# Moving the high half of the expert-weight split from GpSimd to ScalarE, with the weight-preparation handshake rearranged around it

A Trainium2 kernel in raw Bass, reviewed for correctness before it was run.

## The reference

~~~python
import numpy as np
import jax
import jax.numpy as jnp
def _softmax(x, axis=-1):
    return jax.nn.softmax(x, axis=axis)
def _gelu(x):
    return jax.nn.gelu(x, approximate=True)
def _silu(x):
    return jax.nn.silu(x)
def _sigmoid(x):
    return jax.nn.sigmoid(x)
def _layernorm(x, axis=-1, eps=1e-05):
    m = jnp.mean(x, axis=axis, keepdims=True)
    v = jnp.var(x, axis=axis, keepdims=True)
    return (x - m) / jnp.sqrt(v + eps)
def _scatter_add(tgt, idx, src, axis=0):
    return tgt.at[idx].add(src)
def _segment_sum(src, seg, n):
    return jax.ops.segment_sum(src, seg, n)
kernel_name = 'mk_adaln_ffn_d1_seqx_r4_70ee34'
def setup_inputs(seed: int=0):
    np.random.seed(seed)
    _w = jnp.asarray
    def _rec_inputs():
        import jax
        import jax.numpy as jnp
        _rk = jax.random.key(seed)
        x = -0.000125 + 0.9999 * jax.random.normal(jax.random.fold_in(_rk, 1), (64, 64, 512), jnp.float32)
        _lenS = 64 - jax.random.randint(jax.random.fold_in(_rk, 7), (64,), 0, max(1, 64 // 4) + 1, jnp.int32)
        _lenS2 = 64 - jax.random.randint(jax.random.fold_in(_rk, 8), (64,), 0, max(1, 64 // 4) + 1, jnp.int32)
        itok_B_0_7 = jax.random.randint(jax.random.fold_in(_rk, 11), (64,), 0, 8, jnp.int32)
        fside_8xS_0 = -0.00162727 + 0.0609077 * jax.random.normal(jax.random.fold_in(_rk, 12), (8, 64), jnp.float32)
        return (x, itok_B_0_7, fside_8xS_0)
    x, itok_B_0_7, fside_8xS_0 = _rec_inputs()
    def _L0_cond_setup():
        import jax, jax.numpy as jnp
        import numpy as np
        B, C, T = (64, 64, 512)
        D, N = (64, 8)
        key = jax.random.key(seed)
        k_x, k_s, k_w, k_b = jax.random.split(key, 4)
        scale = 1.0 / np.sqrt(C)
        x = jax.random.normal(k_x, (B, C, T), dtype=jnp.float32)
        subjects = jax.random.randint(k_s, (B,), 0, N, dtype=jnp.int64)
        weights = jax.random.normal(k_w, (N, C, D), dtype=jnp.float32) * scale
        bias = jax.random.normal(k_b, (N, D), dtype=jnp.float32) * scale
        return {'x': x, 'subjects': subjects, 'weights': weights, 'bias': bias}
    _L0_cond_all = _L0_cond_setup()
    _L0_cond_in = {k: v for k, v in _L0_cond_all.items() if k in ('weights',)}
    del _L0_cond_all
    def _L0_ffn_setup():
        import jax, jax.numpy as jnp
        import numpy as np
        NUM_EXPERTS = 16
        TOP_K = 4
        N_GROUP = 4
        TOPK_GROUP = 2
        SCALING = 2.5
        def _route(x, gate_weight, expert_bias):
            logits = x @ gate_weight.T
            scores = jax.nn.sigmoid(logits)
            biased = scores + expert_bias[None, :]
            T = x.shape[0]
            gsz = NUM_EXPERTS // N_GROUP
            grp = biased.reshape(T, N_GROUP, gsz)
            top2, _ = jax.lax.top_k(grp, 2)
            group_scores = top2.sum(-1)
            _, gidx = jax.lax.top_k(group_scores, TOPK_GROUP)
            gmask = jax.nn.one_hot(gidx, N_GROUP, dtype=scores.dtype).sum(1)
            emask = jnp.repeat(gmask, gsz, axis=1)
            masked = jnp.where(emask > 0, biased, -jnp.inf)
            _, sel = jax.lax.top_k(masked, TOP_K)
            w = jnp.take_along_axis(scores, sel, axis=1)
            w = w / (w.sum(-1, keepdims=True) + 1e-20)
            return (w * SCALING, sel)
        def _moe(x, w, sel, gate_proj, up_proj, down_proj):
            cw = (jax.nn.one_hot(sel, NUM_EXPERTS, dtype=x.dtype) * w[..., None]).sum(1)
            def body(acc, inp):
                g, u, d, we = inp
                y = jax.nn.silu(x @ g.T) * (x @ u.T) @ d.T
                return (acc + we[:, None] * y, None)
            out, _ = jax.lax.scan(body, jnp.zeros_like(x), (gate_proj, up_proj, down_proj, cw.T))
            return out
        key = jax.random.key(seed)
        ks = jax.random.split(key, 9)
        B, S, H, I = (2, 256, 512, 256)
        w = lambda k, shape: jax.random.normal(k, shape, jnp.float32) * 0.02
        return {'hidden_states': jax.random.normal(ks[0], (B, S, H), jnp.float32), 'gate_weight': w(ks[1], (NUM_EXPERTS, H)), 'expert_bias': jnp.zeros((NUM_EXPERTS,), jnp.float32), 'gate_proj': w(ks[2], (NUM_EXPERTS, I, H)), 'up_proj': w(ks[3], (NUM_EXPERTS, I, H)), 'down_proj': w(ks[4], (NUM_EXPERTS, H, I)), 'shared_gate': w(ks[5], (I, H)), 'shared_up': w(ks[6], (I, H)), 'shared_down': w(ks[7], (H, I))}
    _L0_ffn_all = _L0_ffn_setup()
    _L0_ffn_in = {k: v for k, v in _L0_ffn_all.items() if k in ('gate_weight', 'expert_bias', 'gate_proj', 'up_proj', 'down_proj', 'shared_gate', 'shared_up', 'shared_down')}
    del _L0_ffn_all
    return {'x': x, 'itok_B_0_7': itok_B_0_7, 'fside_8xS_0': fside_8xS_0, 'L0_cond_weights': _L0_cond_in['weights'], 'L0_ffn_gate_weight': _L0_ffn_in['gate_weight'], 'L0_ffn_expert_bias': _L0_ffn_in['expert_bias'], 'L0_ffn_gate_proj': _L0_ffn_in['gate_proj'], 'L0_ffn_up_proj': _L0_ffn_in['up_proj'], 'L0_ffn_down_proj': _L0_ffn_in['down_proj'], 'L0_ffn_shared_gate': _L0_ffn_in['shared_gate'], 'L0_ffn_shared_up': _L0_ffn_in['shared_up'], 'L0_ffn_shared_down': _L0_ffn_in['shared_down']}
def reference(x, itok_B_0_7, fside_8xS_0, L0_cond_weights, L0_ffn_gate_weight, L0_ffn_expert_bias, L0_ffn_gate_proj, L0_ffn_up_proj, L0_ffn_down_proj, L0_ffn_shared_gate, L0_ffn_shared_up, L0_ffn_shared_down):
    import jax
    import jax.numpy as jnp
    def _L0_cond_ref(x, subjects, weights, bias):
        import jax, jax.numpy as jnp
        import numpy as np
        B, C, T = (64, 64, 512)
        D, N = (64, 8)
        w = weights[subjects]
        b = bias[subjects]
        out = jnp.einsum('bct,bcd->bdt', x, w)
        out = out + b[:, :, None]
        return out
    def _L0_ffn_ref(hidden_states, gate_weight, expert_bias, gate_proj, up_proj, down_proj, shared_gate, shared_up, shared_down):
        import jax, jax.numpy as jnp
        import numpy as np
        NUM_EXPERTS = 16
        TOP_K = 4
        N_GROUP = 4
        TOPK_GROUP = 2
        SCALING = 2.5
        def _route(x, gate_weight, expert_bias):
            logits = x @ gate_weight.T
            scores = jax.nn.sigmoid(logits)
            biased = scores + expert_bias[None, :]
            T = x.shape[0]
            gsz = NUM_EXPERTS // N_GROUP
            grp = biased.reshape(T, N_GROUP, gsz)
            top2, _ = jax.lax.top_k(grp, 2)
            group_scores = top2.sum(-1)
            _, gidx = jax.lax.top_k(group_scores, TOPK_GROUP)
            gmask = jax.nn.one_hot(gidx, N_GROUP, dtype=scores.dtype).sum(1)
            emask = jnp.repeat(gmask, gsz, axis=1)
            masked = jnp.where(emask > 0, biased, -jnp.inf)
            _, sel = jax.lax.top_k(masked, TOP_K)
            w = jnp.take_along_axis(scores, sel, axis=1)
            w = w / (w.sum(-1, keepdims=True) + 1e-20)
            return (w * SCALING, sel)
        def _moe(x, w, sel, gate_proj, up_proj, down_proj):
            cw = (jax.nn.one_hot(sel, NUM_EXPERTS, dtype=x.dtype) * w[..., None]).sum(1)
            def body(acc, inp):
                g, u, d, we = inp
                y = jax.nn.silu(x @ g.T) * (x @ u.T) @ d.T
                return (acc + we[:, None] * y, None)
            out, _ = jax.lax.scan(body, jnp.zeros_like(x), (gate_proj, up_proj, down_proj, cw.T))
            return out
        B, S, H = hidden_states.shape
        x = hidden_states.reshape(-1, H)
        w, sel = _route(x, gate_weight, expert_bias)
        out = _moe(x, w, sel, gate_proj, up_proj, down_proj)
        shared = jax.nn.silu(x @ shared_gate.T) * (x @ shared_up.T) @ shared_down.T
        return (out + shared).reshape(B, S, H)
    x = x + _L0_ffn_ref(_L0_cond_ref(x, itok_B_0_7, L0_cond_weights, fside_8xS_0), L0_ffn_gate_weight, L0_ffn_expert_bias, L0_ffn_gate_proj, L0_ffn_up_proj, L0_ffn_down_proj, L0_ffn_shared_gate, L0_ffn_shared_up, L0_ffn_shared_down)
    return x
_drawn_inputs = setup_inputs
def setup_inputs(seed=0):
    import zlib
    import numpy as np
    out = dict(_drawn_inputs(seed))
    spreads = {'L0_ffn_expert_bias': (0.0, 0.1)}
    factors = {'fside_8xS_0': 6.835}
    for name, (base, spread) in spreads.items():
        noise = np.random.default_rng([zlib.crc32(name.encode()), seed]).standard_normal(out[name].shape)
        drawn = base * np.exp(spread * noise) if base else spread * noise
        out[name] = jnp.asarray(drawn.astype(out[name].dtype))
    for name, factor in factors.items():
        out[name] = (out[name] * factor).astype(out[name].dtype)
    return out
~~~

## The kernel before

This version passed the check below.

~~~python
from contextlib import ExitStack
import concourse.bass as bass
from concourse import mybir
F32 = mybir.dt.float32
F32R = mybir.dt.float32r
I32 = mybir.dt.int32
U32 = mybir.dt.uint32
ALU = mybir.AluOpType
ACT = mybir.ActivationFunctionType
AX = mybir.AxisListType
P = 128
B, C, H = 64, 64, 512
N = B * C
NT = N // P
E, TOPK = 16, 4
NG, GS, TOPG = 4, 4, 2
SCALING = 2.5
I = 256
HK, IK = H // P, I // P
UP = HK * 2 * I
EW = UP + IK * H
NS = 8
NR = (N * TOPK + E * (P - 1)) // P
NRP = NR + NR % 2
RING = 4
BIG = 3.0e38
class Tile:
    def __init__(self, rnd, slot):
        self.rnd, self.slot = rnd, slot
    def __add__(self, d):
        return Tile(self.rnd + (self.slot + d) // RING, (self.slot + d) % RING)
    def done(self, d=0):
        return self.rnd * RING + (self.slot + d)
def tile_at(n):
    return Tile(n // RING, n % RING)
def run_tiles(eng, first, head, rounds, tail, step):
    for n in range(first, first + head):
        step(tile_at(n), n)
    start = first + head
    with eng.Fori(0, rounds) as turn:
        for j in range(RING):
            step(Tile(turn + (start + j) // RING, (start + j) % RING), None)
    for n in range(start + RING * rounds, start + RING * rounds + tail):
        step(tile_at(n), n)
def build(nc, x, itok, fside, cond_w, gate_w, expert_bias, ffn_w, out):
    x_rows = x.rearrange("b c t -> (b c) t")
    h_rows = nc.dram_tensor("h_rows", [N + P, H + E], F32).ap()
    with ExitStack() as ctx:
        def sb(name, shape, dt=F32):
            return ctx.enter_context(nc.sbuf_tensor(name, shape, dt))
        def ps(name):
            return ctx.enter_context(nc.psum_tensor(name, [P, 512], F32))
        def sem(name):
            return ctx.enter_context(nc.semaphore(name))
        ident = sb("ident", [P, P])
        before = sb("before", [P, P])
        ones = sb("ones", [P, P])
        key16 = sb("key16", [P, E])
        iota_lane = sb("iota_lane", [P, P])
        iota_tile = sb("iota_tile", [P, NRP])
        iota_full = sb("iota_full", [P, NT])
        token1 = sb("token1", [P, NT])
        pad_row = sb("pad_row", [P, 1])
        part_no = sb("part_no", [P, 1])
        itok_row = sb("itok_row", [1, B], I32)
        itok8 = sb("itok8", [NS, B], I32)
        subj1h = sb("subj1h", [NS, B])
        fside2 = sb("fside2", [NS, 2 * C])
        bias_tok = sb("bias_tok", [P, NT])
        gate_sb = sb("gate_sb", [P, HK * E])
        ebias = sb("ebias", [P, E])
        raw_w = sb("raw_w", [P, 2 * EW])
        split_w = sb("split_w", [P, 2 * 2 * EW], F32R)
        cond_sb = sb("cond_sb", [P, NS * C])
        x_all = sb("x_all", [P, NT, H])
        cw_ring = sb("cw_ring", [P, RING, P])
        tok_ring = sb("tok_ring", [P, RING, H + E])
        aT = sb("aT", [P, 2, H])
        xT_hi = sb("xT_hi", [P, 2, H], F32R)
        xT_lo = sb("xT_lo", [P, 2, H], F32R)
        silu, hid = aT[:, :, 0:I], aT[:, :, I:2 * I]
        hidT_hi = sb("hidT_hi", [P, 2, I], F32R)
        hidT_lo = sb("hidT_lo", [P, 2, I], F32R)
        y_ring = sb("y_ring", [P, RING, H])
        zeros = y_ring[:].rearrange("p r h -> p (r h)")[:, 0:H + E]
        gidx_s = [sb(f"gidx{s}", [P, 1], U32) for s in range(RING)]
        sidx_s = [sb(f"sidx{s}", [P, 1], U32) for s in range(RING)]
        scores = sb("scores", [P, NT * E])
        passing = [raw_w[:, EW + k * NT * E:EW + (k + 1) * NT * E] for k in range(TOPK + 2)]
        assert (TOPK + 2) * NT * E <= EW and (NR + E + 2) * E <= EW
        biased, t0, chosen = passing[0], passing[1], passing[2:]
        t1 = sb("t1", [P, NT * E])
        mask = sb("mask", [P, NT * E])
        small = [aT[:, k % 2, k // 2 * NT * NG:(k // 2 + 1) * NT * NG] for k in range(6)]
        red = sb("red", [P, NT])
        red2 = sb("red2", [P, NT])
        weights_te = sb("weights_te", [P, NT, E])
        slot_f = sb("slot_f", [P, NT, TOPK])
        slot_i = sb("slot_i", [P, NT * TOPK], I32)
        part_i = sb("part_i", [P, NT * TOPK], I32)
        slot_tile = sb("slot_tile", [P, NT, TOPK])
        slot_lane = sb("slot_lane", [P, NT, TOPK])
        e0 = sb("e0", [P, E])
        e1 = sb("e1", [P, E])
        tiles_e = sb("tiles_e", [P, E])
        used = sb("used", [1, E])
        turn_e = sb("turn_e", [1, E])
        turn_tmp = sb("turn_tmp", [1, E])
        n_used = sb("n_used", [1, 1])
        cmp_te = raw_w[0:1, EW:EW + NR * E]
        cmp_qe = raw_w[0:1, EW + NR * E:EW + (NR + E + 2) * E]
        order_f = sb("order_f", [1, E + 2])
        eid_f = sb("eid_f", [1, NR])
        turn_f = sb("turn_f", [1, NR + 1])
        prep_f = sb("prep_f", [1, NR])
        prep_t = sb("prep_t", [1, NR])
        order = sb("order", [1, E + 2], I32)
        eid = sb("eid", [1, NR], I32)
        turn_i = sb("turn_i", [1, NR + 1], I32)
        woff = sb("woff", [1, NR], I32)
        need = sb("need", [1, NR], I32)
        prep_odd = sb("prep_odd", [1, NR], I32)
        prep = sb("prep", [1, NR], I32)
        lane1h = sb("lane1h", [P, 2, TOPK, P], F32R)
        entry = sb("entry", [P, 2, TOPK, NRP], F32R)
        idx_all = sb("idx_all", [P, NR], U32)
        pad_tmp = sb("pad_tmp", [P, NR])
        psT = [ps(f"psT{i}") for i in range(2)]
        psGU = [ps(f"psGU{i}") for i in range(2)]
        psY = [ps(f"psY{i}") for i in range(2)]
        psH = ps("psH")
        psM = ps("psM")
        consts = sem("consts")
        pool_step = sem("pool_step")
        small_loaded = sem("small_loaded")
        raw_loaded = sem("raw_loaded")
        shared_loaded = sem("shared_loaded")
        hi_split = sem("hi_split")
        split_done = sem("split_done")
        x_in = [sem(f"x_in{s}") for s in range(RING)]
        cond_w_ready = sem("cond_w_ready")
        weights_ready = sem("weights_ready")
        weights_stored = sem("weights_stored")
        xhi_ready = sem("xhi_ready")
        hidhi_ready = sem("hidhi_ready")
        subj_ready = sem("subj_ready")
        bias_ps = sem("bias_ps")
        cond_done = sem("cond_done")
        h_ready = sem("h_ready")
        h_stored = [sem(f"h_stored{s}") for s in range(RING)]
        pads_stored = sem("pads_stored")
        a_xposed = sem("a_xposed")
        a_xT_ready = sem("a_xT_ready")
        logits_done = sem("logits_done")
        scored = sem("scored")
        dve = sem("dve")
        mask_ready = sem("mask_ready")
        prefix_done = sem("prefix_done")
        expert_tab = sem("expert_tab")
        entry_ready = sem("entry_ready")
        table_done = sem("table_done")
        slots_ready = sem("slots_ready")
        h_loaded = [sem(f"h_loaded{s}") for s in range(RING)]
        gathered = [sem(f"gathered{s}") for s in range(RING)]
        out_stored = [sem(f"out_stored{s}") for s in range(RING)]
        scattered = sem("scattered")
        idx_copied = sem("idx_copied")
        pool_clear = sem("pool_clear")
        xposed = sem("xposed")
        xT_ready = sem("xT_ready")
        gu_done = sem("gu_done")
        silu_ready = sem("silu_ready")
        hid_ready = sem("hid_ready")
        hid_xposed = sem("hid_xposed")
        hidT_ready = sem("hidT_ready")
        down_done = sem("down_done")
        y_ready = sem("y_ready")
        SMALL = 8 * 16
        COND = (0, RING, NT // RING - 1, 2)
        SHARED = (0, RING, NT // RING - 2, RING)
        TURNS = (NR - 4) // RING
        ROUTED = (NT, NR - 3 - RING * TURNS, TURNS, 3)
        LAST = NT + NR - 1
        def rows(t, ap):
            return ap[bass.ds(t.done() * P, P), 0:H]
        block = ctx.enter_context(nc.Block())
        @block.sync
        def _(sp):
            sp.dma_start(itok_row[:], itok.unsqueeze(0)).then_inc(small_loaded, 16)
            sp.dma_start(itok8[:], itok.partition_broadcast(NS)).then_inc(small_loaded, 16)
            for half in range(2):
                sp.dma_start(fside2[:, half * C:(half + 1) * C], fside).then_inc(small_loaded, 16)
                sp.dma_start(cond_sb[half * C:(half + 1) * C, :].rearrange("c (n d) -> c n d", d=C),
                             cond_w.rearrange("n c d -> c n d")).then_inc(small_loaded, 16)
            sp.dma_start(gate_sb[:], gate_w).then_inc(small_loaded, 16)
            sp.dma_start(ebias[:], expert_bias.partition_broadcast(P)).then_inc(small_loaded, 16)
            def load_x(t, n):
                if n is None or n >= RING:
                    sp.wait_ge(x_in[t.slot], t.rnd * 16)
                sp.dma_start(x_all[:, bass.ds(t.done(), 1), :].rearrange("p o h -> p (o h)"),
                             rows(t, x_rows)).then_inc(x_in[t.slot], 16)
            for n in range(RING):
                load_x(tile_at(n), n)
            def cond_step(t, n):
                if n is None or n + RING < NT:
                    load_x(t + RING, None if n is None else n + RING)
                elif n + RING == NT:
                    sp.dma_start(raw_w[:, 0:EW], ffn_w[E]).then_inc(shared_loaded, 16)
                sp.wait_ge(h_ready, t.done(1))
                sp.dma_start(rows(t, h_rows), tok_ring[:, t.slot, 0:H]).then_inc(h_stored[t.slot], 16)
            run_tiles(sp, 0, RING, NT // RING - 2, RING, cond_step)
            for s in range(RING):
                sp.wait_ge(h_stored[s], 16 * (NT // RING))
            def load_h(t):
                sp.dma_start(tok_ring[:, t.slot, 0:H], rows(t, h_rows)).then_inc(h_loaded[t.slot], 16)
            sp.wait_ge(a_xposed, NT)
            for n in range(RING - 1):
                load_h(tile_at(n))
            def shared_step(t, n):
                if n is None or n + 3 < NT:
                    if n is None or n > 0:
                        sp.wait_ge(xposed, t.done())
                    load_h(t + 3)
                sp.wait_ge(y_ready, t.done(1))
                sp.dma_start(rows(t, out), y_ring[:, t.slot, :]).then_inc(out_stored[t.slot], 16)
            run_tiles(sp, *SHARED, shared_step)
        @block.gpsimd
        def _(pool):
            count = [0]
            def link(ins):
                count[0] += 1
                ins.then_inc(pool_step, 1)
                pool.wait_ge(pool_step, count[0])
            link(pool.memset(cw_ring[:], 0.0))
            link(pool.memset(zeros, 0.0))
            link(pool.memset(ident[:], 0.0))
            link(pool.memset(ones[:], 1.0))
            link(pool.affine_select(out=ident[:], in_=ident[:], compare_op=ALU.not_equal, fill=1.0,
                                    base=0, pattern=[[-1, P]], channel_multiplier=1))
            link(pool.affine_select(out=before[:], in_=ones[:], compare_op=ALU.is_gt, fill=0.0,
                                    base=0, pattern=[[1, P]], channel_multiplier=-1))
            def iota(t, step, base, per_partition):
                link(pool.iota(t[:], [[step, t.shape[1]]], base=base, channel_multiplier=per_partition,
                               allow_small_or_imprecise_dtypes=True))
            iota(key16, -1, E, 0)
            iota(iota_lane, 1, 0, 0)
            iota(iota_tile, 1, 0, 0)
            iota(iota_full, P, 0, 0)
            iota(token1, P, 1, 1)
            iota(pad_row, 0, N + 1, 1)
            iota(part_no, 0, 0, 1)
            pool.sem_inc(consts, 1)
            pool.dma_start(h_rows[N:N + P, :], zeros).then_inc(pads_stored, 16)
            pool.dma_start(out[N:N + P, :], zeros[:, 0:H]).then_inc(pads_stored, 16)
            pool.wait_ge(small_loaded, SMALL)
            def cond_step(t, n):
                for half in range(2):
                    subject = pool.value_load(itok_row[0:1, bass.ds(t.done() * 2 + half, 1)],
                                              min_val=0, max_val=NS - 1)
                    if half == 0 and (n is None or n >= RING):
                        pool.wait_ge(cond_done, t.done(1 - RING))
                        pool.sem_inc(pool_clear, 1)
                    a, b = half * C, half * C + C
                    pool.tensor_copy(cw_ring[a:b, t.slot, a:b],
                                     cond_sb[a:b, bass.ds(subject * C, C)]).then_inc(cond_w_ready, 1)
            run_tiles(pool, COND[0], COND[1], COND[2], 0, cond_step)
            def split(raw, high, low, turn):
                pool.tensor_copy(high, raw).then_inc(hi_split, 1)
                pool.wait_ge(hi_split, turn + 1)
                pool.tensor_tensor(low, raw, high.bitcast(F32), ALU.subtract).then_inc(split_done, 1)
            def slot_of(turn_mod):
                raw = raw_w[:, bass.ds(turn_mod * EW, EW)]
                return (raw, split_w[:, bass.ds(turn_mod * (2 * EW), EW)],
                        split_w[:, bass.ds(turn_mod * (2 * EW) + EW, EW)])
            def load_raw(turn, turn_mod):
                expert = pool.value_load(order[0:1, bass.ds(turn, 1)], min_val=0, max_val=E - 1)
                pool.dma_start(raw_w[:, bass.ds(turn_mod * EW, EW)],
                               ffn_w[bass.ds(expert, 1), :, :].rearrange("o p w -> (o p) w")
                               ).then_inc(raw_loaded, 16)
            pool.wait_ge(cond_w_ready, 2 * NT)
            pool.wait_ge(shared_loaded, 16)
            split(*slot_of(0), 0)
            pool.wait_ge(expert_tab, 1)
            load_raw(1, 1)
            pool.wait_ge(raw_loaded, 16)
            split(*slot_of(1), 1)
            pool.wait_ge(split_done, 2)
            load_raw(2, 0)
            pool.wait_ge(weights_ready, 1)
            pool.dma_start(h_rows[0:N, H:H + E].rearrange("(c p) e -> p c e", p=P), weights_te[:]
                           ).then_inc(weights_stored, 16)
            pool.wait_ge(weights_stored, 16)
            pool.wait_ge(slots_ready, 1)
            pool.wait_ge(pads_stored, 32)
            for s in range(RING):
                pool.wait_ge(h_stored[s], 16 * (NT // RING))
                pool.wait_ge(out_stored[s], 16 * (NT // RING))
            def copy_idx(dst, t, nth):
                pool.tensor_copy(dst[:], idx_all[:, bass.ds(t.done(-NT), 1)]).then_inc(idx_copied, 1)
                pool.wait_ge(idx_copied, nth)
            def gather(t, nth):
                copy_idx(gidx_s[t.slot], t, nth)
                pool.sem_inc(pool_clear, 1)
                pool.indirect_dma_start(tok_ring[:, t.slot, :], None, h_rows[:, :],
                                        bass.IndirectOffsetOnAxis(gidx_s[t.slot][:], 0)
                                        ).then_inc(gathered[t.slot], 16)
            def scatter(t, n, nth):
                copy_idx(sidx_s[t.slot], t, nth)
                pool.wait_ge(y_ready, t.done(1))
                if n != NT:
                    pool.wait_ge(scattered, t.done(-NT) * 16)
                pool.sem_inc(pool_clear, 1)
                pool.indirect_dma_start(out[:, :], bass.IndirectOffsetOnAxis(sidx_s[t.slot][:], 0),
                                        y_ring[:, t.slot, :], None, compute_op=ALU.add
                                        ).then_inc(scattered, 16)
            pool.wait_ge(xposed, NT)
            for n in range(3):
                gather(tile_at(NT + n), n + 1)
            def routed_step(t, n):
                r = t.done(-NT)
                if n is None or n + 3 <= LAST:
                    if n != NT:
                        pool.wait_ge(hid_ready, t.done())
                    gather(t + 3, r * 2 + (4 if n == NT else 3))
                    nth = r * 2 + 4
                else:
                    nth = 2 * (NR - 3) + 3 + (n - (LAST - 2))
                if n != NT:
                    scatter(t + -1, None if n is None else n - 1, nth)
                turn = pool.value_load(prep[0:1, bass.ds(r, 1)], min_val=0, max_val=E)
                with pool.If(turn):
                    pool.wait_ge(down_done, t.done())
                    odd = pool.value_load(prep_odd[0:1, bass.ds(r, 1)], min_val=0, max_val=1)
                    pool.wait_ge(raw_loaded, turn * 16)
                    pool.sem_inc(pool_clear, 1)
                    split(*slot_of(odd), turn)
                    pool.wait_ge(split_done, turn + 1)
                    pool.sem_inc(pool_clear, 1)
                    load_raw(turn + 1, 1 - odd)
            run_tiles(pool, *ROUTED, routed_step)
            scatter(tile_at(LAST), LAST, 2 * NR)
            pool.wait_ge(scattered, 16 * NR)
        @block.scalar
        def _(act):
            def cond_step(t, n):
                if n is None or 1 <= n <= NT:
                    act.wait_ge(a_xposed, t.done())
                    if n is None or n >= 3:
                        act.wait_ge(logits_done, t.done(-2))
                    act.activation(aT[:, (t.slot + 1) % 2, :], psT[(t.slot + 1) % 2][:], ACT.Copy
                                   ).then_inc(a_xT_ready, 1)
                if n is None or n >= 2:
                    act.wait_ge(logits_done, t.done(-1))
                    act.activation(scores[:, bass.ds(t.done(-2) * E, E)], psGU[t.slot % 2][:, 0:E],
                                   ACT.Sigmoid).then_inc(scored, 1)
            run_tiles(act, *COND, cond_step)
            def copy_xT(t, n):
                act.wait_ge(xposed, t.done(1))
                if n is None or n >= 2:
                    act.wait_ge(gu_done, t.done(-1))
                act.activation(xT_hi[:, t.slot % 2, :], psT[t.slot % 2][:], ACT.Copy).then_inc(xhi_ready, 1)
            def copy_hidT(t, n):
                act.wait_ge(hid_xposed, t.done(1))
                if n is None or n >= 2:
                    act.wait_ge(down_done, t.done(-1))
                act.activation(hidT_hi[:, t.slot % 2, :], psH[:, 0:I], ACT.Copy).then_inc(hidhi_ready, 1)
            def ffn(run, last):
                first = run[0]
                def step(t, n):
                    if n != first:
                        copy_hidT(t + -1, None if n is None else n - 1)
                    if n is None or n < last:
                        copy_xT(t + 1, None if n is None else n + 1)
                    act.wait_ge(gu_done, t.done(1))
                    if n is None or n >= 2:
                        act.wait_ge(hid_ready, t.done(-1))
                    act.activation(silu[:, t.slot % 2, :], psGU[t.slot % 2][:, 0:I], ACT.Silu
                                   ).then_inc(silu_ready, 1)
                copy_xT(tile_at(first), first)
                run_tiles(act, *run, step)
                copy_hidT(tile_at(last), last)
            ffn(SHARED, NT - 1)
            ffn(ROUTED, LAST)
        @block.tensor
        def _(pe):
            pe.wait_ge(consts, 1)
            pe.wait_ge(small_loaded, SMALL)
            pe.wait_ge(subj_ready, 1)
            subj = subj1h[:, :].rearrange("n (c two) -> n two c", two=2)
            for half in range(2):
                mm = pe.matmul(psH[:, half * NT:(half + 1) * NT], fside2[:], subj[:, half, :],
                               start=True, stop=True)
            mm.then_inc(bias_ps, 1)
            def transposes(dst, src, parts):
                for k in range(parts):
                    mm = pe.transpose(dst[:, k * P:(k + 1) * P], src[:, k * P:(k + 1) * P], ident[:])
                return mm
            def cond_step(t, n):
                if n is None or n < NT:
                    pe.wait_ge(x_in[t.slot], (t.rnd + 1) * 16)
                    pe.wait_ge(cond_w_ready, t.done(1) * 2)
                    if n is None or n >= 2:
                        pe.wait_ge(h_ready, t.done(-1))
                    pe.matmul(psY[t.slot % 2][:], cw_ring[:, t.slot, :],
                              x_all[:, bass.ds(t.done(), 1), :].rearrange("p o h -> p (o h)"),
                              start=True, stop=True).then_inc(cond_done, 1)
                if n is None or 1 <= n <= NT:
                    u = t + -1
                    pe.wait_ge(h_ready, t.done())
                    if n is None or n >= 3:
                        pe.wait_ge(a_xT_ready, t.done(-2))
                    transposes(psT[u.slot % 2], tok_ring[:, u.slot, 0:H], HK).then_inc(a_xposed, 1)
                if n is None or n >= 2:
                    pe.wait_ge(a_xT_ready, t.done(-1))
                    if n is None or n >= 4:
                        pe.wait_ge(scored, t.done(-3))
                    for k in range(HK):
                        mm = pe.matmul(psGU[t.slot % 2][:, 0:E], aT[:, t.slot % 2, k * P:(k + 1) * P],
                                       gate_sb[:, k * E:(k + 1) * E], start=(k == 0), stop=(k == HK - 1))
                    mm.then_inc(logits_done, 1)
            run_tiles(pe, *COND, cond_step)
            pe.wait_ge(scored, NT)
            pe.wait_ge(mask_ready, 1)
            pe.matmul(psH[:], before[:], mask[:], start=True, stop=True)
            pe.matmul(psM[:], ones[:], mask[:], start=True, stop=True).then_inc(prefix_done, 1)
            pe.wait_ge(split_done, 1)
            def xpose(t, n, routed):
                if routed:
                    pe.wait_ge(gathered[t.slot], (t.rnd - (NT // RING - 1)) * 16)
                else:
                    pe.wait_ge(h_loaded[t.slot], (t.rnd + 1) * 16)
                if n is None or n >= 2:
                    pe.wait_ge(xT_ready, t.done(-1))
                transposes(psT[t.slot % 2], tok_ring[:, t.slot, 0:H], HK).then_inc(xposed, 1)
            def xpose_hid(t, n):
                pe.wait_ge(hid_ready, t.done(1))
                if n is None or n >= 1:
                    pe.wait_ge(hidT_ready, t.done())
                transposes(psH, hid[:, t.slot % 2, :], IK).then_inc(hid_xposed, 1)
            def weights(t, routed):
                if not routed:
                    return lambda col: split_w[:, col:col + H]
                at = pe.value_load(woff[0:1, bass.ds(t.done(-NT), 1)], min_val=0, max_val=2 * EW)
                return lambda col: split_w[:, bass.ds(at + col, H)]
            def split_product(dst, high, low, slot, parts, w, col):
                for k in range(parts):
                    c = slice(k * P, (k + 1) * P)
                    for a, at in ((high, 0), (high, EW), (low, 0)):
                        mm = pe.matmul(dst, a[:, slot, c], w(at + col + k * H), start=(k == 0 and a is high and at == 0),
                                       stop=(k == parts - 1 and a is low))
                return mm
            def gate_up(t, n, w, needed):
                if needed is not None:
                    pe.wait_ge(split_done, needed)
                pe.wait_ge(xT_ready, t.done(1))
                if n is None or n >= 2:
                    pe.wait_ge(hid_ready, t.done(-1))
                split_product(psGU[t.slot % 2][:], xT_hi, xT_lo, t.slot % 2, HK, w, 0).then_inc(gu_done, 1)
            def down(t, n, w):
                pe.wait_ge(hidT_ready, t.done(1))
                if n is None or n >= 2:
                    pe.wait_ge(y_ready, t.done(-1))
                split_product(psY[t.slot % 2][:], hidT_hi, hidT_lo, t.slot % 2, IK, w, UP).then_inc(down_done, 1)
            def fill_slots(t, n):
                pe.wait_ge(entry_ready, t.done(1))
                for k in range(TOPK):
                    mm = pe.matmul(psM[:, 0:NRP], lane1h[:, t.slot % 2, k, :], entry[:, t.slot % 2, k, :],
                                   start=(n == 0 and k == 0), stop=(n == NT - 1 and k == TOPK - 1),
                                   skip_group_check=True)
                mm.then_inc(table_done, 1)
            def ffn(run, last, routed):
                first = run[0]
                def step(t, n):
                    prev = None if n is None else n - 1
                    w = weights(t, routed)
                    needed = None
                    if routed:
                        needed = pe.value_load(need[0:1, bass.ds(t.done(-NT), 1)], min_val=1, max_val=E + 1)
                    w_prev = weights(t + -1, routed) if n != first else None
                    if n != first:
                        xpose_hid(t + -1, prev)
                    if n is None or n < last:
                        xpose(t + 1, None if n is None else n + 1, routed)
                    gate_up(t, n, w, needed)
                    if n != first:
                        down(t + -1, prev, w_prev)
                        if not routed:
                            fill_slots(t + -1, prev)
                xpose(tile_at(first), first, routed)
                run_tiles(pe, *run, step)
                w = weights(tile_at(last), routed)
                xpose_hid(tile_at(last), last)
                down(tile_at(last), last, w)
                if not routed:
                    fill_slots(tile_at(last), last)
            ffn(SHARED, NT - 1, False)
            pe.wait_ge(expert_tab, 1)
            ffn(ROUTED, LAST, True)
        @block.vector
        def _(v):
            count = [0]
            def link(ins):
                count[0] += 1
                ins.then_inc(dve, 1)
                v.wait_ge(dve, count[0])
            def tt(o, a, b, op):
                link(v.tensor_tensor(o, a, b, op))
            v.wait_ge(consts, 1)
            v.wait_ge(small_loaded, SMALL)
            v.tensor_scalar(subj1h[:], itok8[:], part_no[0:NS, 0:1], None, ALU.is_equal).then_inc(subj_ready, 1)
            v.wait_ge(bias_ps, 1)
            for half in range(2):
                a, b = half * C, half * C + C
                link(v.tensor_copy(bias_tok[a:b, :], psH[a:b, half * NT:(half + 1) * NT]))
            def cond_step(t, n):
                v.wait_ge(cond_done, t.done(1))
                if n is None or n >= RING:
                    v.wait_ge(h_stored[t.slot], t.rnd * 16)
                    v.wait_ge(a_xposed, t.done(1 - RING))
                v.tensor_scalar(tok_ring[:, t.slot, 0:H], psY[t.slot % 2][:], bias_tok[:, bass.ds(t.done(), 1)],
                                None, ALU.add).then_inc(h_ready, 1)
            run_tiles(v, COND[0], COND[1], COND[2], 0, cond_step)
            def per_chunk(ap, n):
                return ap.rearrange("p (c n) -> p c n", n=n)
            def spread(ap, n):
                return ap.unsqueeze(2).to_broadcast([P, ap.shape[1], n])
            def over_chunks(ap):
                return ap.unsqueeze(1).to_broadcast([P, NT, ap.shape[1]])
            def pick(onehot, values, n, keys, again):
                val, one, tmp = per_chunk(values, n), per_chunk(onehot, n), per_chunk(t1[:, 0:NT * n], n)
                link(v.tensor_reduce(red[:], val, AX.X, ALU.max))
                tt(tmp, val, spread(red[:], n), ALU.is_equal)
                tt(tmp, tmp, over_chunks(keys), ALU.mult)
                link(v.tensor_reduce(red2[:], tmp, AX.X, ALU.max))
                tt(one, tmp, spread(red2[:], n), ALU.is_equal)
                if again:
                    link(v.scalar_tensor_tensor(out=values, in0=onehot, scalar=-BIG, in1=values,
                                                op0=ALU.mult, op1=ALU.add))
            v.wait_ge(scored, NT)
            tt(per_chunk(biased[:], E), per_chunk(scores[:], E), over_chunks(ebias[:]), ALU.add)
            four = biased[:, :].rearrange("p (g j) -> p j g", j=GS)
            hi1, lo1, hi2, lo2, s4, s5 = small
            tt(hi1, four[:, 0, :], four[:, 1, :], ALU.max)
            tt(lo1, four[:, 0, :], four[:, 1, :], ALU.min)
            tt(hi2, four[:, 2, :], four[:, 3, :], ALU.max)
            tt(lo2, four[:, 2, :], four[:, 3, :], ALU.min)
            tt(s4, hi1, hi2, ALU.max)
            tt(s5, hi1, hi2, ALU.min)
            tt(lo1, lo1, lo2, ALU.max)
            tt(s5, s5, lo1, ALU.max)
            tt(s4, s4, s5, ALU.add)
            pick(hi1, s4, NG, key16[:, E - NG:E], True)
            pick(hi2, s4, NG, key16[:, E - NG:E], False)
            tt(hi1, hi1, hi2, ALU.add)
            link(v.tensor_scalar(hi1, hi1, -1.0, BIG, ALU.add, ALU.mult))
            by_group = biased[:, :].rearrange("p (g j) -> p g j", j=GS)
            tt(by_group, by_group, spread(hi1, GS), ALU.add)
            for k in range(TOPK):
                pick(chosen[k][:], biased[:], E, key16[:], k < TOPK - 1)
            tt(mask[:], chosen[0][:], chosen[1][:], ALU.add)
            tt(t0[:], chosen[2][:], chosen[3][:], ALU.add)
            v.tensor_tensor(mask[:], mask[:], t0[:], ALU.add).then_inc(mask_ready, 1)
            v.wait_ge(mask_ready, 1)
            by_token = weights_te[:].rearrange("p c e -> p (c e)")
            tt(by_token, mask[:], scores[:], ALU.mult)
            link(v.tensor_reduce(red[:], weights_te[:], AX.X, ALU.add))
            link(v.tensor_scalar(red[:], red[:], 1e-20, None, ALU.add))
            link(v.reciprocal(red[:], red[:]))
            tt(weights_te[:], weights_te[:], spread(red[:], E), ALU.mult)
            v.tensor_scalar(by_token, by_token, SCALING, None, ALU.mult).then_inc(weights_ready, 1)
            v.wait_ge(prefix_done, 1)
            link(v.tensor_copy(t0[:], psM[:]))
            src, dst = t0, t1
            d = 1
            while d < NT:
                v.tensor_copy(dst[:, 0:d * E], src[:, 0:d * E])
                tt(dst[:, d * E:], src[:, d * E:], src[:, 0:(NT - d) * E], ALU.add)
                src, dst = dst, src
                d *= 2
            total = src[:, (NT - 1) * E:NT * E]
            steps = biased[:, :].rearrange("p (e j) -> p e j", j=NT)
            tt(steps, spread(total, NT), iota_full[:].unsqueeze(1).to_broadcast([P, E, NT]), ALU.is_gt)
            link(v.tensor_reduce(tiles_e[:], steps, AX.X, ALU.add))
            es, ed = tiles_e, e0
            d = 1
            while d < E:
                v.tensor_copy(ed[:, 0:d], es[:, 0:d])
                tt(ed[:, d:], es[:, d:], es[:, 0:E - d], ALU.add)
                es, ed = ed, (e1 if ed is e0 else e0)
                d *= 2
            ends = es
            starts = e0 if ends is e1 else e1
            tt(starts[:], ends[:], tiles_e[:], ALU.subtract)
            link(v.tensor_scalar(starts[:], starts[:], float(P), None, ALU.mult))
            link(v.tensor_tensor(dst[:], src[:], psM[:], ALU.subtract))
            tt(dst[:], dst[:], psH[:], ALU.add)
            tt(per_chunk(dst[:], E), per_chunk(dst[:], E), over_chunks(starts[:]), ALU.add)
            for k in range(TOPK):
                tt(src[:], chosen[k][:], dst[:], ALU.mult)
                link(v.tensor_reduce(slot_f[:, :, k], per_chunk(src[:], E), AX.X, ALU.add))
            link(v.tensor_copy(slot_i[:], slot_f[:].rearrange("p c k -> p (c k)")))
            link(v.tensor_scalar(part_i[:], slot_i[:], P.bit_length() - 1, None, ALU.logical_shift_right))
            link(v.tensor_copy(slot_tile[:].rearrange("p c k -> p (c k)"), part_i[:]))
            link(v.tensor_scalar(part_i[:], slot_i[:], P - 1, None, ALU.bitwise_and))
            link(v.tensor_copy(slot_lane[:].rearrange("p c k -> p (c k)"), part_i[:]))
            link(v.tensor_scalar(used[:], tiles_e[0:1, :], 0.0, None, ALU.is_gt))
            link(v.tensor_reduce(n_used[:], used[:], AX.X, ALU.add))
            qs, qd = used, turn_e
            d = 1
            while d < E:
                v.tensor_copy(qd[:, 0:d], qs[:, 0:d])
                tt(qd[:, d:], qs[:, d:], qs[:, 0:E - d], ALU.add)
                qs, qd = qd, (turn_tmp if qd is turn_e else turn_e)
                d *= 2
            tt(qd[:], qs[:], used[:], ALU.mult)
            expert_no = iota_tile[0:1, 0:E]
            qe = cmp_qe[:, :].rearrange("p (q e) -> p q e", e=E)
            tt(qe, iota_tile[0:1, 0:E + 2].unsqueeze(2).to_broadcast([1, E + 2, E]),
               qd[:].unsqueeze(1).to_broadcast([1, E + 2, E]), ALU.is_equal)
            tt(qe, qe, expert_no.unsqueeze(1).to_broadcast([1, E + 2, E]), ALU.mult)
            link(v.tensor_reduce(order_f[:, 1:E + 2], qe[:, 1:E + 2, :], AX.X, ALU.add))
            link(v.memset(order_f[:, 0:1], 0.0))
            link(v.tensor_copy(order[:], order_f[:]))
            te = cmp_te[:, :].rearrange("p (r e) -> p r e", e=E)
            tt(te, iota_tile[0:1, 0:NR].unsqueeze(2).to_broadcast([1, NR, E]),
               ends[0:1, :].unsqueeze(1).to_broadcast([1, NR, E]), ALU.is_ge)
            link(v.tensor_reduce(eid_f[:], te, AX.X, ALU.add))
            link(v.tensor_scalar(eid[:], eid_f[:], float(E - 1), None, ALU.min))
            tt(te, te, used[:].unsqueeze(1).to_broadcast([1, NR, E]), ALU.mult)
            link(v.memset(turn_f[:, 0:1], 0.0))
            link(v.tensor_reduce(turn_f[:, 1:NR + 1], te, AX.X, ALU.add))
            link(v.tensor_scalar(turn_f[:, 1:NR + 1], turn_f[:, 1:NR + 1], 1.0, n_used[:, 0:1], ALU.add, ALU.min))
            link(v.tensor_copy(turn_i[:], turn_f[:]))
            link(v.tensor_scalar(need[:], turn_f[:, 1:NR + 1], 1.0, None, ALU.add))
            link(v.tensor_scalar(turn_i[:], turn_i[:], 1, None, ALU.bitwise_and))
            link(v.tensor_scalar(woff[:], turn_i[:, 1:NR + 1], float(2 * EW), None, ALU.mult))
            tt(prep_t[:], turn_f[:, 1:NR + 1], turn_f[:, 0:NR], ALU.not_equal)
            link(v.tensor_scalar(prep_f[:], turn_f[:, 1:NR + 1], n_used[:, 0:1], None, ALU.is_lt))
            tt(prep_t[:], prep_t[:], prep_f[:], ALU.mult)
            link(v.tensor_scalar(prep_f[:], turn_f[:, 1:NR + 1], 1.0, None, ALU.add))
            tt(prep_t[:], prep_t[:], prep_f[:], ALU.mult)
            link(v.tensor_copy(prep[:], prep_t[:]))
            v.tensor_scalar(prep_odd[:], prep[:], 1, None, ALU.bitwise_and).then_inc(expert_tab, 1)
            def split_x(t):
                v.wait_ge(xhi_ready, t.done(1))
                v.tensor_tensor(xT_lo[:, t.slot % 2, :], psT[t.slot % 2][:], xT_hi[:, t.slot % 2, :].bitcast(F32),
                                ALU.subtract).then_inc(xT_ready, 1)
            def split_hid(t):
                v.wait_ge(hidhi_ready, t.done(1))
                v.tensor_tensor(hidT_lo[:, t.slot % 2, :], psH[:, 0:I], hidT_hi[:, t.slot % 2, :].bitcast(F32),
                                ALU.subtract).then_inc(hidT_ready, 1)
            def mix(t, n, expert):
                v.wait_ge(silu_ready, t.done(1))
                if n is None or n >= 2:
                    v.wait_ge(hid_xposed, t.done(-1))
                half = t.slot % 2
                gate, up = silu[:, half, :], psGU[half][:, I:2 * I]
                if expert is None:
                    ins = v.tensor_tensor(hid[:, half, :], gate, up, ALU.mult)
                else:
                    ins = v.scalar_tensor_tensor(out=hid[:, half, :], in0=gate,
                                                 scalar=tok_ring[:, t.slot, bass.ds(expert + H, 1)],
                                                 in1=up, op0=ALU.mult, op1=ALU.mult)
                ins.then_inc(hid_ready, 1)
            def finish(t, n, routed):
                v.wait_ge(down_done, t.done(1))
                if routed:
                    if n is None or n >= NT + RING:
                        v.wait_ge(scattered, t.done(1 - RING - NT) * 16)
                    else:
                        v.wait_ge(out_stored[t.slot], 16 * (NT // RING))
                    v.tensor_copy(y_ring[:, t.slot, :], psY[t.slot % 2][:]).then_inc(y_ready, 1)
                else:
                    if n is None or n >= RING:
                        v.wait_ge(out_stored[t.slot], t.rnd * 16)
                    elif n < 2:
                        v.wait_ge(pads_stored, 32)
                    v.tensor_tensor(y_ring[:, t.slot, :], psY[t.slot % 2][:],
                                    x_all[:, bass.ds(t.done(), 1), :].rearrange("p o h -> p (o h)"),
                                    ALU.add).then_inc(y_ready, 1)
            def make_entries(t, n):
                c = t.done()
                if n is None or n >= 2:
                    v.wait_ge(table_done, t.done(-1))
                half = t.slot % 2
                lanes = slot_lane[:, bass.ds(c, 1), :].rearrange("p o k -> p (o k)")
                v.tensor_tensor(lane1h[:, half], iota_lane[:].unsqueeze(1).to_broadcast([P, TOPK, P]),
                                lanes.unsqueeze(2).to_broadcast([P, TOPK, P]), ALU.is_equal)
                for k in range(TOPK):
                    ins = v.tensor_scalar(entry[:, half, k, :], iota_tile[:],
                                          slot_tile[:, bass.ds(c, 1), k:k + 1].rearrange("p o k -> p (o k)"),
                                          token1[:, bass.ds(c, 1)], ALU.is_equal, ALU.mult)
                ins.then_inc(entry_ready, 1)
            def ffn(run, last, routed):
                first = run[0]
                def step(t, n):
                    expert = None
                    if routed:
                        expert = v.value_load(eid[0:1, bass.ds(t.done(-NT), 1)], min_val=0, max_val=E - 1)
                    if n != first:
                        split_hid(t + -1)
                    if n is None or n < last:
                        split_x(t + 1)
                    mix(t, n, expert)
                    if n != first:
                        finish(t + -1, None if n is None else n - 1, routed)
                    if not routed:
                        make_entries(t, n)
                split_x(tile_at(first))
                run_tiles(v, *run, step)
                split_hid(tile_at(last))
                finish(tile_at(last), last, routed)
            ffn(SHARED, NT - 1, False)
            v.wait_ge(table_done, NT)
            link(v.tensor_scalar(pad_tmp[:], psM[:, 0:NR], 0.0, pad_row[:, 0:1], ALU.is_equal, ALU.mult))
            v.scalar_tensor_tensor(out=idx_all[:], in0=psM[:, 0:NR], scalar=-1.0, in1=pad_tmp[:],
                                   op0=ALU.add, op1=ALU.add).then_inc(slots_ready, 1)
            ffn(ROUTED, LAST, True)
def kernel(x, itok_B_0_7, fside_8xS_0, L0_cond_weights, L0_ffn_gate_weight, L0_ffn_expert_bias,
           L0_ffn_gate_proj, L0_ffn_up_proj, L0_ffn_down_proj, L0_ffn_shared_gate, L0_ffn_shared_up,
           L0_ffn_shared_down):
    import numpy as np
    import concourse.bacc as bacc
    from concourse.bass_utils import run_bass_kernel_spmd as run
    def columns(w):
        e, n, k = w.shape
        return w.transpose(0, 2, 1).reshape(e, k // P, P, n).transpose(0, 2, 1, 3)
    gate = np.concatenate([L0_ffn_gate_proj, np.asarray(L0_ffn_shared_gate)[None]])
    up = np.concatenate([L0_ffn_up_proj, np.asarray(L0_ffn_shared_up)[None]])
    down = np.concatenate([L0_ffn_down_proj, np.asarray(L0_ffn_shared_down)[None]])
    ffn_w = np.concatenate([np.concatenate([columns(gate), columns(up)], axis=3).reshape(E + 1, P, UP),
                            columns(down).reshape(E + 1, P, IK * H)], axis=2)
    arrays = {
        "x": np.ascontiguousarray(x),
        "itok": np.ascontiguousarray(itok_B_0_7),
        "fside": np.ascontiguousarray(fside_8xS_0),
        "cond_w": np.ascontiguousarray(L0_cond_weights),
        "gate_w": np.ascontiguousarray(columns(np.asarray(L0_ffn_gate_weight)[None])[0].reshape(P, HK * E)),
        "expert_bias": np.ascontiguousarray(L0_ffn_expert_bias),
        "ffn_w": np.ascontiguousarray(ffn_w),
    }
    nc = bacc.Bacc("TRN2", target_bir_lowering=False, num_devices=1)
    args = [nc.dram_tensor(n, a.shape, mybir.dt.from_np(a.dtype), kind="ExternalInput").ap()
            for n, a in arrays.items()]
    out = nc.dram_tensor("out", [N + P, H], F32, kind="ExternalOutput").ap()
    build(nc, *args, out)
    r = run(nc, [arrays], core_ids=[0])
    return r.results[0]["out"][:N].reshape(B, C, H)
~~~

## The change

Each expert's fp32 weights are split into a rounded float32r high part and a float32r remainder, and GpSimd used to compute both. This version lets ScalarE write the high part with an ACT.Copy and signal it on `high_ready`, while GpSimd keeps the subtraction, `split_done` and the raw weight loads. ScalarE takes over the waits for the raw load and for the last `down` that used the slot. GpSimd does its half one routed step later, before that step's scatter, so that the weights are ready for the next tile's gate and up products.

~~~diff
--- before.py
+++ after.py
@@ -134,9 +134,9 @@
         pool_step = sem("pool_step")
         small_loaded = sem("small_loaded")
         raw_loaded = sem("raw_loaded")
         shared_loaded = sem("shared_loaded")
-        hi_split = sem("hi_split")
+        high_ready = sem("high_ready")
         split_done = sem("split_done")
         x_in = [sem(f"x_in{s}") for s in range(RING)]
         cond_w_ready = sem("cond_w_ready")
         weights_ready = sem("weights_ready")
@@ -180,8 +180,11 @@
         SHARED = (0, RING, NT // RING - 2, RING)
         TURNS = (NR - 4) // RING
         ROUTED = (NT, NR - 3 - RING * TURNS, TURNS, 3)
         LAST = NT + NR - 1
+        def split_slot(parity):
+            return (raw_w[:, bass.ds(parity * EW, EW)], split_w[:, bass.ds(parity * (2 * EW), EW)],
+                    split_w[:, bass.ds(parity * (2 * EW) + EW, EW)])
         def rows(t, ap):
             return ap[bass.ds(t.done() * P, P), 0:H]
         block = ctx.enter_context(nc.Block())
         @block.sync
@@ -263,29 +266,25 @@
                     a, b = half * C, half * C + C
                     pool.tensor_copy(cw_ring[a:b, t.slot, a:b],
                                      cond_sb[a:b, bass.ds(subject * C, C)]).then_inc(cond_w_ready, 1)
             run_tiles(pool, COND[0], COND[1], COND[2], 0, cond_step)
-            def split(raw, high, low, turn):
-                pool.tensor_copy(high, raw).then_inc(hi_split, 1)
-                pool.wait_ge(hi_split, turn + 1)
+            def split_low(parity, turn):
+                raw, high, low = split_slot(parity)
+                pool.wait_ge(high_ready, turn + 1)
+                pool.sem_inc(pool_clear, 1)
                 pool.tensor_tensor(low, raw, high.bitcast(F32), ALU.subtract).then_inc(split_done, 1)
-            def slot_of(turn_mod):
-                raw = raw_w[:, bass.ds(turn_mod * EW, EW)]
-                return (raw, split_w[:, bass.ds(turn_mod * (2 * EW), EW)],
-                        split_w[:, bass.ds(turn_mod * (2 * EW) + EW, EW)])
             def load_raw(turn, turn_mod):
                 expert = pool.value_load(order[0:1, bass.ds(turn, 1)], min_val=0, max_val=E - 1)
                 pool.dma_start(raw_w[:, bass.ds(turn_mod * EW, EW)],
                                ffn_w[bass.ds(expert, 1), :, :].rearrange("o p w -> (o p) w")
                                ).then_inc(raw_loaded, 16)
             pool.wait_ge(cond_w_ready, 2 * NT)
-            pool.wait_ge(shared_loaded, 16)
-            split(*slot_of(0), 0)
+            split_low(0, 0)
             pool.wait_ge(expert_tab, 1)
             load_raw(1, 1)
+            split_low(1, 1)
             pool.wait_ge(raw_loaded, 16)
-            split(*slot_of(1), 1)
-            pool.wait_ge(split_done, 2)
+            pool.wait_ge(split_done, 1)
             load_raw(2, 0)
             pool.wait_ge(weights_ready, 1)
             pool.dma_start(h_rows[0:N, H:H + E].rearrange("(c p) e -> p c e", p=P), weights_te[:]
                            ).then_inc(weights_stored, 16)
@@ -325,16 +324,15 @@
                     nth = r * 2 + 4
                 else:
                     nth = 2 * (NR - 3) + 3 + (n - (LAST - 2))
                 if n != NT:
+                    next_weights(r + -1)
                     scatter(t + -1, None if n is None else n - 1, nth)
+            def next_weights(r):
                 turn = pool.value_load(prep[0:1, bass.ds(r, 1)], min_val=0, max_val=E)
                 with pool.If(turn):
-                    pool.wait_ge(down_done, t.done())
                     odd = pool.value_load(prep_odd[0:1, bass.ds(r, 1)], min_val=0, max_val=1)
-                    pool.wait_ge(raw_loaded, turn * 16)
-                    pool.sem_inc(pool_clear, 1)
-                    split(*slot_of(odd), turn)
+                    split_low(odd, turn)
                     pool.wait_ge(split_done, turn + 1)
                     pool.sem_inc(pool_clear, 1)
                     load_raw(turn + 1, 1 - odd)
             run_tiles(pool, *ROUTED, routed_step)
@@ -363,9 +361,19 @@
                 act.wait_ge(hid_xposed, t.done(1))
                 if n is None or n >= 2:
                     act.wait_ge(down_done, t.done(-1))
                 act.activation(hidT_hi[:, t.slot % 2, :], psH[:, 0:I], ACT.Copy).then_inc(hidhi_ready, 1)
-            def ffn(run, last):
+            def split_high(parity):
+                raw, high, low = split_slot(parity)
+                act.activation(high, raw, ACT.Copy).then_inc(high_ready, 1)
+            def next_weights(t):
+                turn = act.value_load(prep[0:1, bass.ds(t.done(-NT), 1)], min_val=0, max_val=E)
+                with act.If(turn):
+                    odd = act.value_load(prep_odd[0:1, bass.ds(t.done(-NT), 1)], min_val=0, max_val=1)
+                    act.wait_ge(raw_loaded, turn * 16)
+                    act.wait_ge(down_done, t.done())
+                    split_high(odd)
+            def ffn(run, last, routed):
                 first = run[0]
                 def step(t, n):
                     if n != first:
                         copy_hidT(t + -1, None if n is None else n - 1)
@@ -375,13 +383,21 @@
                     if n is None or n >= 2:
                         act.wait_ge(hid_ready, t.done(-1))
                     act.activation(silu[:, t.slot % 2, :], psGU[t.slot % 2][:, 0:I], ACT.Silu
                                    ).then_inc(silu_ready, 1)
+                    if routed:
+                        next_weights(t)
+                    elif n == first:
+                        act.wait_ge(raw_loaded, 16)
+                        split_high(1)
                 copy_xT(tile_at(first), first)
                 run_tiles(act, *run, step)
                 copy_hidT(tile_at(last), last)
-            ffn(SHARED, NT - 1)
-            ffn(ROUTED, LAST)
+            act.wait_ge(shared_loaded, 16)
+            split_high(0)
+            ffn(SHARED, NT - 1, False)
+            act.wait_ge(expert_tab, 1)
+            ffn(ROUTED, LAST, True)
         @block.tensor
         def _(pe):
             pe.wait_ge(consts, 1)
             pe.wait_ge(small_loaded, SMALL)
~~~

## The check

The check is the build for the chip, then a run in the instruction-level simulator with its race detector on. The run must end, and the outputs must be finite and agree with the reference within bounds. The ways it can end:

A. it passes
B. a data race: two accesses to the same memory (SBUF, PSUM or DRAM) that nothing orders, a PSUM bank conflict among them
C. a semaphore race: a wait that different increments can meet, or an increment or clear that is not ordered with a wait and can change what the wait sees
D. deadlock or hang: instructions wait on each other for ever, whether the build finds the cycle, the simulator stops, or the run times out
E. NaN or inf turns up in an output or on the way
F. wrong values: finite, but they differ from the reference by more than the check allows
G. a read of memory that was never written or still holds another tile's data, or an access out of bounds
H. the build refuses the kernel: no space, an operand or instruction that the hardware rules do not allow, or a check of the builder such as low-precision accumulation
I. the chip stops the program with an error

## The review, before the run

**Deadlock, the first risk.** ScalarE now blocks inside step t on `act.wait_ge(down_done, t.done())`, which is `down(t-1)`.
- TensorE issues that product in its step t, after `gate_up(t)`. It needs `copy_hidT(t-1)`, which opens ScalarE's step t, and `y_ready` from `finish(t-3)`. Neither comes after the block.
- The tight case is an expert with a single tile t-1. `gate_up(t)` needs turn T split. ScalarE writes its high part in step t-1, after `silu(t-1)`.
- GpSimd does the low part in step t, after `hid_ready >= t` (`mix(t-1)`) and before `scatter(t-1)`. That scatter needs `down(t-1)`, which follows `gate_up(t)`, so the call must come before the scatter, and it does.
- The next raw load is issued in the same call, so ScalarE's following `raw_loaded` wait can be met.

**Prologue.** ScalarE splits slot 0 after `shared_loaded`, and GpSimd then does low 0.
- GpSimd waits for `expert_tab` and issues `load_raw(1, 1)`. ScalarE waits for `raw_loaded` 16 only after `silu(0)`, which already depends on VectorE having passed `expert_tab`.
- TensorE needs only `split_done` 1 to start. There is no cycle.

**Counts.** `high_ready` reaches 1 and 2 in the prologue, then turn+1 for turns 2 and up. GpSimd waits for turn+1.
- NR = 143 and ROUTED is 4 + 4·34 + 3 = 143 steps.
- GpSimd runs `next_weights(r + -1)` for r = 1..142, so it skips prep[142]. That entry is always 0: a later expert would need a 144th tile. ScalarE's branch at LAST is therefore not taken, and the two sides match.
- The gather and scatter copies keep their order, so the `nth` values still hold.

**raw_w.** `load_raw(2, 0)` overwrites slot 0. Its readers are high 0 (`high_ready` 1 seen by GpSimd) and low 0 (`pool.wait_ge(split_done, 1)`). Low 1 may still run, but it reads the other half.
- In the loop, `load_raw(turn + 1, 1 - odd)` follows `high_ready` and `split_done` at turn+1, which cover both readers of turn-1.
- Slot 1 also holds VectorE routing scratch; the first load still follows `expert_tab`.

**split_w.** ScalarE writes the high part after `down_done` proves that the previous turn's last tile is finished.
- GpSimd writes the low part after `high_ready`, so it inherits that order. VectorE's `split_x` already reads PSUM through such a chain, waiting only for `xhi_ready`.
- The old low subtraction also reads the old high part. ScalarE's overwrite is behind `raw_loaded`, whose DMA was issued after that subtraction's `split_done`.

**Semaphore races.** GpSimd no longer waits on `raw_loaded` in the loop, yet issues the next DMA on it. The order runs from the load through ScalarE's wait and `high_ready` to GpSimd. `h_stored` already works this way, through VectorE and `h_ready`.
- No `high_ready` increment can overtake its wait, since each needs a raw load issued after the previous wait.
- `split_done >= 1` may see 2, but both increments come from GpSimd in order, and TensorE already waited on 1 under the same conditions.

**Reads.** ScalarE loads `prep` and `prep_odd` after `act.wait_ge(expert_tab, 1)`; `prep` is completed by `link` and `prep_odd` carries that increment. Parity is bounded to 0..1, so slices end at 2·EW and 4·EW.

**Operands and numerics.** ACT.Copy into F32R is already used for `xT_hi` and `hidT_hi`. EW = 3072 is far below the 64K SBUF limit on the Trainium skill's ScalarE page. The subtraction uses the rounded value actually stored, so the remainder stays consistent. No PSUM bank changes hands.

**Python.** GpSimd's `next_weights` is defined after `routed_step` but before `run_tiles` calls it. `hi_split` and `slot_of` have no remaining users.

The least trusted place is ScalarE's `next_weights`: a new branch on that engine with two register waits and an activation whose source and destination are both addressed by register. TensorE and GpSimd already combine register waits with register addresses.

A 86%, B 3%, C 3%, D 4%, E 0.5%, F 1%, G 0.5%, H 1.5%, I 0.5%

Forecast: A.

## The result

The version passed the check.

## An earlier try

An earlier version of this change deadlocked:

~~~text
DeadlockException: Deadlock detected!
simulate(): machine quiescent with 5 timeline(s) still parked — deadlock:
  core 0 I-1230: parked on SemWait { wait: SyncWait { sync_type: semaphore, id: 159, ant_name: Some("y_ready"), wait_mode: sem_ge_reg, wait_value: None, wait_reg: Some("Pool_tmp_1194") }, receive_overhead_ns: 8 }
  core 0 I-2312: parked on SemWait { wait: SyncWait { sync_type: semaphore, id: 153, ant_name: Some("gu_done"), wait_mode: sem_ge_reg, wait_value: None, wait_reg: Some("Activation_tmp_2244") }, receive_overhead_ns: 4 }
  core 0 I-4002: parked on SemWait { wait: SyncWait { sync_type: semaphore, id: 106, ant_name: Some("split_done"), wait_mode: sem_ge_reg, wait_value: None, wait_reg: Some("PE_tmp_load_need_3970") }, receive_overhead_ns: 12 }
  core 0 I-5677: parked on SemWait { wait: SyncWait { sync_type: semaphore, id: 154, ant_name: Some("silu_ready"), wait_mode: sem_ge_reg, wait_value: None, wait_reg: Some("DVE_tmp_5631") }, receive_overhead_ns: 11 }
[cut]
~~~

From that version to this one:

~~~diff
--- before.py
+++ after.py
@@ -325,9 +325,8 @@
                 else:
                     nth = 2 * (NR - 3) + 3 + (n - (LAST - 2))
                 if n != NT:
+                    next_weights(r + -1)
                     scatter(t + -1, None if n is None else n - 1, nth)
-                if n != NT:
-                    next_weights(r + -1)
             def next_weights(r):
                 turn = pool.value_load(prep[0:1, bass.ds(r, 1)], min_val=0, max_val=E)
                 with pool.If(turn):
~~~

## Why

The version passed, and the earlier try shows which placement it depends on. The only difference between the two is whether GpSimd calls `next_weights(r + -1)` before or after `scatter(t + -1, ...)`.

**Where the earlier try stopped.** Take a turn with a single tile t-1, so that tile t opens the next turn.
- TensorE's step t runs `xpose_hid(t-1)`, `xpose(t+1)`, `gate_up(t)`, `down(t-1)`. `gate_up` first runs `pe.wait_ge(split_done, needed)`, so `down(t-1)` sits behind the new turn's split.
- VectorE's step t runs `mix(t)` before `finish(t-1)`. `mix(t)` needs `silu(t)`, which needs `gate_up(t)`. `finish(t-1)` also needs `down(t-1)`.
- GpSimd's step t, in the earlier try, ran `scatter(t-1)` and then the low split. The scatter has `pool.wait_ge(y_ready, t.done(1))`, which only `finish(t-1)` meets.

So GpSimd held `split_done` behind `y_ready`, VectorE held `y_ready` behind `silu_ready`, ScalarE held `silu_ready` behind `gu_done`, and TensorE held `gu_done` behind `split_done`. The printed waits fit: `y_ready` on GpSimd, `split_done` with `PE_tmp_load_need_3970` on TensorE, `gu_done` on ScalarE, `silu_ready` on VectorE. ScalarE was not parked on `raw_loaded` or `down_done`, so the new ScalarE block was not the holder. GpSimd's `y_ready` value sits in a register, which places the stop in the `Fori` part. The trip itself is not printed.

**Why this version gets through.** `next_weights(r + -1)` now precedes the scatter. It waits only for `high_ready` and its own `split_done`. ScalarE produced that high part in step t-1, after `silu(t-1)`. Its waits there are `raw_loaded` and `act.wait_ge(down_done, t.done())`, which for that step means `down(t-2)`. TensorE issues `down(t-2)` after `gate_up(t-1)`, whose weights are already split. The old kernel could place the call after its scatter, because it prepared one step earlier.

**Counts.** NR is 143, so ROUTED is 4 + 4·34 + 3 steps. GpSimd reads `prep[0]` to `prep[141]`; ScalarE reads all 143. `prep[142]` would need a further expert with a tile beyond the last, so it is 0 and no extra wait arises.

**Reused buffers.**
- `raw_w`: `load_raw(turn + 1, 1 - odd)` follows `high_ready` and `split_done` at turn+1. Both halves' readers of the old contents are then finished. In the prologue `pool.wait_ge(split_done, 1)` is enough, since low 1 reads the other slot.
- `split_w`, high: ScalarE waits for `down_done` against TensorE, and through `raw_loaded` follows the old low subtraction. Without the `down_done` wait it could overwrite weights that a `down` still reads (not run).
- `split_w`, low: `pool.wait_ge(high_ready, turn + 1)` carries the `down_done` order across to GpSimd.
- `raw_loaded`: each load is issued only after the previous one was seen complete, directly in the prologue and through `high_ready` in the loop. One load is in flight at a time.

**Numbers.** The low part is `raw` minus the stored `high`, so the pair matches whichever engine rounded.

**Not settled.** No run leaves out the waits on `down_done`, `high_ready` or `split_done`; their need is read from the code. The routing counts are not printed, so the single-tile turn is inferred from the stop. The fifth parked timeline is cut.

## On a chip

Not run on a chip. The pass leaves open how ScalarE rounds a Copy into float32r there; nothing shown settles that, though the code subtracts the stored high part. The Trainium skill's DMA page warns that two DMAs in flight on one semaphore can satisfy a wait early, and the code keeps `raw_loaded` to one load in flight.

## The review in hindsight

The forecast was right, and the deciding step was the one the earlier try supports: "The tight case is an expert with a single tile t-1", followed by "so the call must come before the scatter, and it does". The review placed `gate_up(t)` ahead of `down(t-1)` on TensorE and the low split ahead of `scatter(t-1)` on GpSimd, and the second of these orders separates the deadlock from the pass.

It gave only one route from `gate_up(t)` to the scatter, through `down(t-1)`. VectorE's order of `mix(t)` before `finish(t-1)` is a second, and it explains the `silu_ready` park. The conclusion does not change.

It named ScalarE's `next_weights` as the least trusted place. In the earlier stop ScalarE was parked on `gu_done`, beyond that block; the sensitive line was on GpSimd.

## What to carry to other kernels

When work moves one pipeline step later on an in-order engine, list every wait that now precedes it in that engine's stream, and check whether any of them needs the result of the moved work. Trace the shortest case, here a turn of one tile, because longer turns leave enough slack to hide the cycle. When a wait moves to another engine, follow the chain of semaphores back to each buffer's last reader. Where waits on a shared DMA semaphore must tell one load from the next, check that no more than one load is in flight on it.
